# A change to a kernel

A Trainium2 kernel in raw Bass. Each change is traced through the code before it is run; then its result is given, and at the end why.

## The inputs

The reference program's inputs, by name, type and shape:

~~~text
x: float32 [8, 256, 256]
ctx_2048: float32 [8, 64, 256]
itok_Sx4_0_63: int32 [256, 4]
pos_BxS2: int32 [8, 64]
itok_BxS_4096_4607: int32 [8, 256]
L0_attn_Wq: float32 [256, 2048]
L0_attn_Wk: float32 [256, 512]
L0_attn_Wv: float32 [256, 512]
L0_attn_Wo: float32 [2048, 256]
L0_xattn_desc_router: float32 [64, 256]
L0_xattn_W_q: float32 [256, 256]
L0_xattn_b_q: float32 [256]
L0_ffn_router_w: float32 [16, 256]
L0_ffn_expert_bias: float32 [16]
L0_ffn_gate_proj: float32 [16, 256, 224]
L0_ffn_up_proj: float32 [16, 256, 224]
L0_ffn_down_proj: float32 [16, 224, 256]
L1_attn_Wq: float32 [256, 2048]
L1_attn_Wk: float32 [256, 2048]
L1_attn_Wv: float32 [256, 4096]
L1_attn_Wo: float32 [4096, 256]
L1_attn_Wa: float32 [256, 16]
L1_attn_Wb: float32 [256, 16]
L1_attn_qcw: float32 [2048, 4]
L1_attn_qcb: float32 [2048]
L1_attn_kcw: float32 [2048, 4]
L1_attn_kcb: float32 [2048]
L1_attn_vcw: float32 [4096, 4]
L1_attn_vcb: float32 [4096]
L1_xattn_Wq: float32 [2048, 256]
L1_xattn_Wk: float32 [512, 256]
L1_xattn_Wv: float32 [512, 256]
L1_xattn_Wo: float32 [256, 2048]
L1_xattn_q_norm_w: float32 [128]
L1_xattn_k_norm_w: float32 [128]
L1_ffn_gate_weight: float32 [128, 256]
L1_ffn_gate_up_proj: float32 [48, 192, 256]
L1_ffn_down_proj: float32 [48, 256, 96]
L1_ffn_old_to_new: int32 [128]
~~~

## The kernel

This version passes the check below. Parts that the changes do not touch are left out, as marked.

~~~python
from contextlib import ExitStack, contextmanager
import numpy as np
import concourse.bass as bass
from concourse import mybir
F32 = mybir.dt.float32
BF16 = mybir.dt.bfloat16
I32 = mybir.dt.int32
U32 = mybir.dt.uint32
U16 = mybir.dt.uint16
ALU = mybir.AluOpType
ACT = mybir.ActivationFunctionType
AX_X = mybir.AxisListType.X
ds = bass.ds
P = 128
B, S, D = 8, 256, 256
T = B * S
NT = T // P
DC = D // P
TB = S // P
NEG = -1.0e30
LN_EPS = 1e-5
LN_TILES = 4
CTX = 64
HD = 128
H, KVH = 16, 4
G = H // KVH
HALF = HD // 2
class Chain:
    def __init__(self, eng, sem, first):
        self.eng, self.sem, self.first, self.count = eng, sem, first, 0
    def link(self, ins):
        self.count += 1
        ins.then_inc(self.sem, 1)
        self.eng.wait_ge(self.sem, self.first + self.count)
class Core:
    def __init__(self, nc, ins, out, stack):
        self.nc, self.ins, self.out, self.stack = nc, ins, out, stack
        self.ln_calls = 0
        self.attn_calls = 0
        self.phase, self.suffix = None, ""
    def sb(self, name, shape, dt=F32, stack=None):
        return (stack or self.stack).enter_context(self.nc.sbuf_tensor(name, shape, dt))
    def sem(self, name):
        handle = (self.phase or self.stack).enter_context(self.nc.semaphore(name + self.suffix))
        if self.phase:
            self.phase_sems.append(handle)
        return handle
    def lasting_sem(self, name):
        return self.stack.enter_context(self.nc.semaphore(name))
    def sems(self, name):
        return [self.sem(f"{name}{h}") for h in range(2)]
    @contextmanager
    def own_semaphores(self, suffix):
        self.phase, self.phase_sems, self.suffix = ExitStack(), [], suffix
        with self.phase:
            yield
            numbers = sorted(s.num for s in self.phase_sems)
            runs = []
            for n in numbers:
                if runs and runs[-1][-1] == n - 1:
                    runs[-1].append(n)
                else:
                    runs.append([n])
            with self.nc.Block() as block:
                @block.gpsimd
                def _(pool):
                    for r in runs:
                        pool.sem_clear(range(r[0], r[-1] + 1))
        self.phase, self.suffix = None, ""
def load_constants(k):
    nc, ins = k.nc, k.ins
    k.x = k.sb("x", [P, NT, D])
# ... lines 73 to 79 stand in the diff
    k.ln_stats = k.sb("ln_stats", [P, LN_TILES, 6])
    k.ln_mv = k.sb("ln_mv", [P, LN_TILES, 2])
    k.ln_ve = k.sb("ln_ve", [P, LN_TILES])
    k.ln_rstd = k.sb("ln_rstd", [P, LN_TILES])
    k.ln_xn = [k.sb(f"ln_xn{q}", [P, D]) for q in range(LN_TILES)]
    k.ln_chain = k.sem("ln_chain")
    k.ln_var = k.sem("ln_var")
    k.ln_pow = k.sem("ln_pow")
    k.ln_normed = k.sem("ln_normed")
    k.ln_turned = k.sem("ln_turned")
    k.ln_stored = k.sem("ln_stored")
    k.x_loaded = [k.sem(f"x_loaded{i}") for i in range(NT // LN_TILES)]
    k.ident_loaded, k.masks_loaded = k.sem("ident_loaded"), k.sem("masks_loaded")
    made = k.sem("const_made")
    with nc.Block() as block:
        @block.sync
        def _(sp):
            for i in range(NT // LN_TILES):
                t = slice(LN_TILES * i, LN_TILES * (i + 1))
                sp.dma_start(k.x[:, t, :], ins["x"].rearrange("b (t p) d -> p (b t) d", p=P)[:, t, :]).then_inc(k.x_loaded[i], 16)
                if i == 0:
                    sp.dma_start(k.ident[:, :], ins["c_ident"]).then_inc(k.ident_loaded, 16)
        @block.gpsimd
        def _(pool):
            nc.gpsimd.memset(k.mhalf[:, :], -0.5).then_inc(made, 1)
            nc.gpsimd.memset(k.zero[:, :], 0.0).then_inc(made, 1)
            pool.wait_ge(made, 2)
def send_masks(k, sp):
    sp.dma_start(k.identb[:, :], k.ins["c_identb"]).then_inc(k.masks_loaded, 16)
    sp.dma_start(k.causb[:, :], k.ins["c_causb"]).then_inc(k.masks_loaded, 16)
def layernorm(k, rows=None, send=None):
    nc = k.nc
    Q = LN_TILES
    turns = NT // Q
    def xn(i, q):
        return k.ln_xn[q][:, :] if rows is None else rows[:, i * Q + q, :]
    base = k.ln_calls * turns
    k.ln_calls += 1
    first = base == 0
    with nc.Block() as block:
        if send is not None:
            @block.sync
            def _(sp):
                send(sp)
        @block.vector
        def _(dve):
            for i in range(turns):
                if first:
                    dve.wait_ge(k.x_loaded[i], 16)
                for q in range(Q):
                    nc.vector.bn_stats(k.ln_stats[:, q, :], k.x[:, i * Q + q, :]).then_inc(k.ln_chain, 1)
                dve.wait_ge(k.ln_chain, (i + base) * (2 * Q) + Q)
                for q in range(Q):
                    nc.vector.bn_aggr(k.ln_mv[:, q, :], k.ln_stats[:, q, :]).then_inc(k.ln_chain, 1)
                dve.wait_ge(k.ln_chain, (i + base) * (2 * Q) + 2 * Q)
                nc.vector.tensor_scalar(k.ln_ve[:, :], k.ln_mv[:, :, 1], LN_EPS, None, ALU.add).then_inc(k.ln_var, 1)
                dve.wait_ge(k.ln_turned, i + base + 1)
# ... lines 137 to 184 left out
        self.probs_turned = k.sems("probs_turned")
        self.probs_kept_a = k.sems("probs_kept_a")
        self.probs_kept_d = k.sems("probs_kept_d")
        self.mixed = k.sems("mixed")
        self.mix_kept = k.sems("mix_kept")
        self.out_ready = k.sems("out_ready")
        self.out_added = k.sems("out_added")
class AttentionWeights:
    def __init__(self, k, names, st):
        self.loaded = k.sem("at_loaded")
        self.wq = k.sb(f"at{k.attn_calls}_wq", [P, DC, H * HD], F32, st)
        self.wkv = k.sb(f"at{k.attn_calls}_wkv", [P, DC, KVH * 2 * HD], F32, st)
        self.wo = k.sb(f"at{k.attn_calls}_wo", [P, H, D], F32, st)
        self.loads = 3
        self.names = names
    def send(self, k, sp):
        sp.dma_start(self.wq[:, :, :], k.ins[self.names[0]].rearrange("(c p) n -> p c n", p=P)).then_inc(self.loaded, 16)
        sp.dma_start(self.wkv[:, :, :], k.ins[self.names[1]].rearrange("(c p) n -> p c n", p=P)).then_inc(self.loaded, 16)
        sp.dma_start(self.wo[:, :, :], k.ins[self.names[2]].rearrange("(h p) n -> p h n", p=P)).then_inc(self.loaded, 16)
def attention(k, weights, rope, ctx):
    nc = k.nc
    cross = ctx is not None
    scale = float(HD) ** -0.5
    KT = TB + 1 if cross else TB
    NK = S + (CTX if cross else 0)
    krows = [P] * TB + [CTX]
    s = AttentionSemaphores(k)
    chains = k.sems("at_chain")
    wq, wkv, wo = weights.wq, weights.wkv, weights.wo
    with ExitStack() as st:
        def sb(name, shape, dt=F32):
            return k.sb(f"at{k.attn_calls}_{name}", shape, dt, st)
        xb = [sb(f"xb{h}", [P, DC, NK]) for h in range(2)]
        t1 = [sb(f"t1{h}", [P, KT, G + 1, HD]) for h in range(2)]
        t2 = [sb(f"t2{h}", [P, KT, G + 1, HD]) for h in range(2)]
        qT = [sb(f"qT{h}", [P, G, S]) for h in range(2)]
        kT = [sb(f"kT{h}", [P, NK]) for h in range(2)]
        v = [sb(f"v{h}", [P, KT, HD]) for h in range(2)]
        mx = [sb(f"mx{h}", [P, 4]) for h in range(2)]
        nb = [sb(f"nb{h}", [P, 4]) for h in range(2)]
        den = [sb(f"den{h}", [P, 4]) for h in range(2)]
        rden = [sb(f"rden{h}", [P, 4]) for h in range(2)]
        probs = [sb(f"probs{h}", [P, 4, NK]) for h in range(2)]
        shared = [sb(f"shared{h}", [P, max(2 * KT * S, KT * (G + 1) * HD)]) for h in range(2)]
        pT = [b[:, 0:2 * KT * S].rearrange("p (a m s) -> p a m s", a=2, s=S) for b in shared]
        sqs = [b[:, 0:KT * (G + 1) * HD].rearrange("p (t g d) -> p t g d", t=KT, g=G + 1) for b in shared]
        oT = [sb(f"oT{h}", [P, G, S]) for h in range(2)]
        if cross:
            ss = [sb(f"ss{h}", [P, KT, G + 1]) for h in range(2)]
            rs = [sb(f"rs{h}", [P, KT, G + 1]) for h in range(2)]
            esc = [sb(f"esc{h}", [P, TB, G]) for h in range(2)]
        def q_ps(h):
            return k.ps[h][:, 0:TB, :].rearrange("p t (g d) -> p t g d", g=G)
        def kv_ps(h, part):
            return k.ps[h][:, 2, :].rearrange("p (t s d) -> p t s d", t=TB, s=2)[:, :, part, :]
        def ckv_ps(h, part):
            return k.ps[h][0:CTX, 3, part * HD:(part + 1) * HD]
# ... lines 242 to 247 stand in the diff
        def group(u):
            return u // HB
        def turn(u):
            return u % HB
        def schedule(eng, stage):
            stage(0, 0, None)
            stage(1, 0, 0)
            stage(0, 1, 0)
            stage(1, 1, 1)
            with eng.Fori(2, UNITS) as i:
                stage(0, i, i - 1)
                stage(1, i, i)
            stage(0, None, UNITS - 1)
        def wait_before(eng, sem, value):
            if not isinstance(value, int) or value > 0:
                eng.wait_ge(sem, value)
        with nc.Block() as block:
            @block.gpsimd
            def _(pool):
                def take_tokens(h, u):
                    wait_before(pool, s.projected[h], u * 3)
                    xc = nc.gpsimd.tensor_copy(xb[h][:, :, 0:S], k.xnT[:, :, ds(turn(u) * (2 * S) + h * S, S)])
                    if cross:
                        xc = nc.gpsimd.tensor_copy(xb[h][:, :, S:NK], ctx.ctxT[:, :, ds(turn(u) * (2 * CTX) + h * CTX, CTX)])
                    xc.then_inc(s.xb_ready[h], 1)
                def invert_rms(h, u):
                    pool.wait_ge(s.sq_done[h], u + 1)
                    nc.gpsimd.tensor_tensor(rs[h][:, :, :], ss[h][:, :, :],
                                            k.mhalf[:, 0:KT * (G + 1)].rearrange("p (t g) -> p t g", t=KT), ALU.pow)\
                        .then_inc(s.rms_ready[h], 1)
                def stage(h, front, back):
                    if front is not None:
                        take_tokens(h, front)
                        if cross:
                            invert_rms(h, front)
                if cross:
                    for h in range(2):
                        nc.gpsimd.memset(ss[h][:, :, :], 1.0)
                schedule(pool, stage)
            @block.tensor
            def _(pe):
                pe.wait_ge(weights.loaded, 16 * weights.loads)
                def project_q(h, u, t):
                    if t == 0:
                        pe.wait_ge(s.xb_ready[h], u + 1)
                        wait_before(pe, s.out_added[h], u)
                    for c in range(DC):
                        last = nc.tensor.matmul(k.ps[h][:, t, :], xb[h][:, c, t * P:(t + 1) * P],
                                                wq[:, c, ds(group(u) * (G * HD), G * HD)], start=c == 0, stop=c == DC - 1)
                    last.then_inc(s.projected[h], 1)
                def project_kv(h, u, tiles):
                    for t in tiles:
                        o = k.ps[h][0:krows[t], 2 + t // 2, (t % 2) * 2 * HD:(t % 2 + 1) * 2 * HD]
                        for c in range(DC):
                            last = nc.tensor.matmul(o, xb[h][:, c, t * P:t * P + krows[t]],
                                                    wkv[:, c, ds(group(u) * (2 * HD), 2 * HD)],
                                                    start=c == 0, stop=c == DC - 1)
                    if t == KT - 1:
                        last.then_inc(s.projected[h], 1)
                def turn_qk(h, u):
                    pe.wait_ge(s.turned_in[h] if cross else s.summed[h], u + 1)
                    pe.wait_ge(s.v_kept[h], u + 1)
                    for hh in range(G):
                        for t in range(TB):
                            nc.tensor.transpose(slot(h, hh)[:, t * P:(t + 1) * P], t1[h][:, t, hh, :], k.ident[:, :])
                    for t in range(KT):
                        r = krows[t]
                        last = nc.tensor.transpose(k.ps[h][:, 2, t * P:t * P + r], t1[h][0:r, t, G, :],
                                                   k.ident[0:r, 0:r])
                    last.then_inc(s.qk_turned[h], 1)
                def score(h, u, r):
                    if r == 0:
# ... lines 320 to 333 stand in the diff
                    for j in range(KT):
                        w = krows[j]
                        for t in range(TB):
                            if cross or j <= t:
                                last = nc.tensor.transpose(slot(h, (r % 2) * 4 + pieces[j])[0:w, t * P:(t + 1) * P],
                                                           probs[h][:, (r % 2) * TB + t, j * P:j * P + w], k.ident[:, :])
                    last.then_inc(s.probs_turned[h], 1)
                def mix(h, u, r):
                    pe.wait_ge(s.probs_kept_a[h], u * G + (r + 1))
                    pe.wait_ge(s.probs_kept_d[h], u * G + (r + 1))
                    for j in range(KT):
                        w = krows[j]
                        c0 = 0 if cross else j * P
                        last = nc.tensor.matmul(slot(h, (r % 2) * 4 + 3)[:, c0:S], v[h][0:w, j, :],
                                                pT[h][0:w, r % 2, j, c0:S], start=j == 0, stop=j == KT - 1)
                    last.then_inc(s.mixed[h], 1)
                def give(h, u):
                    pe.wait_ge(s.mix_kept[h], u * G + G)
                    for t in range(TB):
                        for hh in range(G):
                            last = nc.tensor.matmul(slot(h, t), oT[h][:, hh, t * P:(t + 1) * P],
                                                    wo[:, ds(group(u) * G + hh, 1), :], start=hh == 0, stop=hh == G - 1)
                    last.then_inc(s.out_ready[h], 1)
                def stage(h, front, back):
                    g = 1 - h
                    if front is not None and cross:
                        project_q(h, front, 0)
                    if back is not None:
                        score(g, back, 0)
                        score(g, back, 1)
                    if front is not None:
                        if not cross:
                            project_q(h, front, 0)
                        project_q(h, front, 1)
                        if early:
                            project_kv(h, front, range(early))
                    if back is not None:
                        turn_probs(g, back, 0)
                        turn_probs(g, back, 1)
                        mix(g, back, 0)
                        mix(g, back, 1)
                        score(g, back, 2)
                        score(g, back, 3)
                    if front is not None:
                        project_kv(h, front, range(early, KT))
                    if back is not None:
                        turn_probs(g, back, 2)
                        turn_probs(g, back, 3)
                        mix(g, back, 2)
                        mix(g, back, 3)
                    if back is not None and cross:
                        give(g, back)
                    if front is not None:
                        turn_qk(h, front)
                    if back is not None and not cross:
                        give(g, back)
                schedule(pe, stage)
            @block.vector
            def _(dve):
                def link(h, u, name, ins_):
                    number = names.index(name)
                    ins_.then_inc(chains[h], 1)
                    dve.wait_ge(chains[h], u * len(names) + (number + 1))
                names = ["max0", "max1", "inv0", "inv1", "max2", "max3", "inv2", "inv3"]
                if cross:
                    names = ["sums"] + names
                def rotate(h, u, part):
                    dve.wait_ge(s.projected[h], u * 3 + (part + 1))
                    cq, sq = rope.q(turn(u), h)
                    ck, sk = rope.k(turn(u), h)
                    q, kk = q_ps(h), kv_ps(h, 0)
                    def each(o1, o2, x, c, sn):
                        nc.vector.tensor_tensor(o1, x, c, ALU.mult)
                        nc.vector.tensor_tensor(o2[..., 0:HALF], x[..., HALF:HD], sn[..., 0:HALF], ALU.mult)
                        return nc.vector.tensor_tensor(o2[..., HALF:HD], x[..., 0:HALF], sn[..., HALF:HD], ALU.mult)
                    if part < TB:
                        t = part
                        each(t1[h][:, t, 0:G, :], t2[h][:, t, 0:G, :], q[:, t],
                             cq[:, t:t + 1, :].to_broadcast([P, G, HD]), sq[:, t:t + 1, :].to_broadcast([P, G, HD]))
                        return
                    last = each(t1[h][:, 0:TB, G, :], t2[h][:, 0:TB, G, :], kk, ck, sk)
                    if cross:
                        cc, sc = rope.c(turn(u), h)
                        last = each(t1[h][0:CTX, TB, G, :], t2[h][0:CTX, TB, G, :], ckv_ps(h, 0), cc, sc)
                    last.then_inc(s.rotated[h], 1)
                def add_halves(h, u):
                    dve.wait_ge(s.rotated[h], u + 1)
                    ad = nc.vector.tensor_tensor(t1[h][:, 0:TB], t1[h][:, 0:TB], t2[h][:, 0:TB], ALU.add)
                    if cross:
                        ad = nc.vector.tensor_tensor(t1[h][0:CTX, TB, G, :], t1[h][0:CTX, TB, G, :],
                                                     t2[h][0:CTX, TB, G, :], ALU.add)
                    ad.then_inc(s.summed[h], 1)
                def rms(h, u):
                    dve.wait_ge(s.projected_sq[h], u + 1)
                    sq = sqs[h]
                    nc.vector.tensor_reduce(ss[h][:, 0:TB, :], sq[:, 0:TB], AX_X, ALU.add)
                    link(h, u, "sums", nc.vector.tensor_reduce(ss[h][0:CTX, TB, G:G + 1], sq[0:CTX, TB, G:G + 1, :], AX_X, ALU.add))
                    nc.vector.tensor_scalar(ss[h][:, 0:TB, :], ss[h][:, 0:TB, :], 1.0 / HD, 1e-6, ALU.mult, ALU.add)
                    nc.vector.tensor_scalar(ss[h][0:CTX, TB, G:G + 1], ss[h][0:CTX, TB, G:G + 1], 1.0 / HD, 1e-6,
                                            ALU.mult, ALU.add).then_inc(s.sq_done[h], 1)
                def rms_keys(h, u):
                    dve.wait_ge(s.rms_ready[h], u + 1)
                    nc.vector.tensor_scalar(esc[h][:, :, :], rs[h][:, 0:TB, 0:G], scale, None, ALU.mult)
                    dve.wait_ge(s.summed[h], u + 1)
                    for t in range(KT):
                        r = krows[t]
                        last = nc.vector.tensor_scalar(t1[h][0:r, t, G, :], t1[h][0:r, t, G, :],
                                                       rs[h][0:r, t, G:G + 1], None, ALU.mult)
                    last.then_inc(s.turned_in[h], 1)
                def row_max(h, u, r):
                    dve.wait_ge(s.scored[h], u * G + (r + 1))
                    b = (r % 2) * TB
                    if cross:
                        link(h, u, f"max{r}", nc.vector.tensor_reduce(mx[h][:, b:b + TB], k.ps[h][:, b:b + TB, 0:NK], AX_X, ALU.max))
                        nc.vector.scalar_tensor_tensor(nb[h][:, b:b + TB], mx[h][:, b:b + TB], -1.0,
# ... lines 449 to 455 stand in the diff
                def norm_probs(h, u, r):
                    dve.wait_ge(s.exp_done[h], u * G + (r + 1))
                    b = (r % 2) * TB
                    link(h, u, f"inv{r}", nc.vector.reciprocal(rden[h][:, b:b + TB], den[h][:, b:b + TB]))
                    for t in range(TB):
                        nk = NK if cross else (t + 1) * P
                        last = nc.vector.tensor_scalar(probs[h][:, b + t, 0:nk], probs[h][:, b + t, 0:nk],
                                                       rden[h][:, b + t:b + t + 1], None, ALU.mult)
                    last.then_inc(s.probs_ready[h], 1)
                def keep_probs(h, u, r):
                    dve.wait_ge(s.probs_turned[h], u * G + (r + 1))
                    piece = slot(h, (r % 2) * 4 + 2)
                    if cross:
                        last = nc.vector.tensor_copy(pT[h][0:CTX, r % 2, TB, :], piece[0:CTX, :])
                    else:
                        last = nc.vector.tensor_copy(pT[h][:, r % 2, 1, P:S], piece[:, P:S])
                    last.then_inc(s.probs_kept_d[h], 1)
                def add_out(h, u):
                    dve.wait_ge(s.out_ready[h], u + 1)
                    xt = k.x[:, ds(turn(u) * (2 * TB) + h * TB, TB), :]
                    nc.vector.tensor_tensor(xt, xt, k.ps[h][:, 0, :].rearrange("p (t d) -> p t d", t=TB),
                                            ALU.add).then_inc(s.out_added[h], 1)
                def stage(h, front, back):
                    g = 1 - h
                    if back is not None:
                        row_max(g, back, 0)
                        row_max(g, back, 1)
                        norm_probs(g, back, 0)
                        norm_probs(g, back, 1)
                        keep_probs(g, back, 0)
                        keep_probs(g, back, 1)
                    if front is not None:
                        rotate(h, front, 0)
                        rotate(h, front, 1)
                    if back is not None:
                        row_max(g, back, 2)
                        row_max(g, back, 3)
                        norm_probs(g, back, 2)
                    if front is not None:
                        rotate(h, front, TB)
                    if back is not None:
                        norm_probs(g, back, 3)
                        keep_probs(g, back, 2)
                        keep_probs(g, back, 3)
                    if front is not None and cross:
                        rms(h, front)
                    if front is not None:
                        add_halves(h, front)
                    if front is not None and cross:
                        rms_keys(h, front)
                    if back is not None:
                        add_out(g, back)
                schedule(dve, stage)
            @block.scalar
            def _(act):
                def keep_v(h, u):
                    act.wait_ge(s.rotated[h], u + 1)
                    if cross:
                        nc.scalar.activation(sqs[h][:, 0:TB, 0:G, :], q_ps(h), ACT.Square)
                        nc.scalar.activation(sqs[h][:, 0:TB, G, :], kv_ps(h, 0), ACT.Square)
                        nc.scalar.activation(sqs[h][0:CTX, TB, G, :], ckv_ps(h, 0), ACT.Square)\
                            .then_inc(s.projected_sq[h], 1)
                        nc.scalar.copy(v[h][0:CTX, TB, :], ckv_ps(h, 1))
                    nc.scalar.copy(v[h][:, 0:TB, :], kv_ps(h, 1)).then_inc(s.v_kept[h], 1)
                def keep_qk(h, u):
                    act.wait_ge(s.qk_turned[h], u + 1)
                    nc.scalar.copy(qT[h][:, :, :], k.ps[h][:, 0:2, :].rearrange("p a (b s) -> p (a b) s", b=2))
                    nc.scalar.copy(kT[h][:, :], k.ps[h][:, 2, 0:NK]).then_inc(s.qk_kept[h], 1)
                def exps(h, u, r):
                    act.wait_ge(s.max_ready[h], u * G + (r + 1))
                    for t in range(TB):
# ... lines 527 to 533 stand in the diff
                    act.wait_ge(s.probs_turned[h], u * G + (r + 1))
                    if cross:
                        last = nc.scalar.copy(pT[h][:, r % 2, 0:TB, :],
                                              k.ps[h][:, (r % 2) * 2, :].rearrange("p (a s) -> p a s", a=TB))
                    else:
                        last = nc.scalar.copy(pT[h][:, r % 2, 0, :], slot(h, (r % 2) * 4))
                    last.then_inc(s.probs_kept_a[h], 1)
                def keep_mix(h, u, r):
                    act.wait_ge(s.mixed[h], u * G + (r + 1))
                    nc.scalar.copy(oT[h][:, r, :], slot(h, (r % 2) * 4 + 3)).then_inc(s.mix_kept[h], 1)
                def stage(h, front, back):
                    g = 1 - h
                    if back is not None:
                        exps(g, back, 0)
                        exps(g, back, 1)
                        keep_probs(g, back, 0)
                        keep_probs(g, back, 1)
                        keep_mix(g, back, 0)
                        keep_mix(g, back, 1)
                        exps(g, back, 2)
                        exps(g, back, 3)
                        keep_probs(g, back, 2)
                    if front is not None:
                        keep_v(h, front)
                    if back is not None:
                        keep_probs(g, back, 3)
                        keep_mix(g, back, 2)
                        keep_mix(g, back, 3)
                    if front is not None:
                        keep_qk(h, front)
                schedule(act, stage)
    k.attn_calls += 1
TOPK_SETS = 2
E0, TOPK0, I0 = 16, 4, 224
IC = I0 // 2
class SetTables:
    def __init__(self, k, st):
        def sb(name, shape, dt=F32):
            return k.sb(f"set_{name}", shape, dt, st)
        self.loaded = k.sem("set_loaded")
        self.wq, self.bq, self.desc = sb("wq", [P, DC, D]), sb("bq", [P, DC]), sb("desc", [P, DC, CTX])
        self.rows = sb("rows", [CTX, B, D])
        self.iota = sb("iota", [P, CTX])
        self.tok_i = sb("tok_i", [P, TB, 4], I32)
    def send(self, k, sp):
        ins = k.ins
        sp.dma_start(self.tok_i[:, :, :], ins["sets"].rearrange("(t p) k -> p t k", p=P)).then_inc(self.loaded, 16)
        sp.dma_start(self.iota[:, :], ins["c_iota"][:, 0:CTX]).then_inc(self.loaded, 16)
        sp.dma_start(self.bq[:, :], ins["w0xb"]).then_inc(self.loaded, 16)
        sp.dma_start(self.wq[:, :, :], ins["w0xq"].rearrange("(c p) n -> p c n", p=P)).then_inc(self.loaded, 16)
        sp.dma_start(self.desc[:, :, :], ins["w0xd"].rearrange("(c p) n -> p c n", p=P)).then_inc(self.loaded, 16)
        sp.dma_start(self.rows[:, :, :], ins["ctx"].rearrange("b n d -> n b d")).then_inc(self.loaded, 16)
def set_attention(k, tables, weights):
    nc, ins = k.nc, k.ins
    scale = float(D) ** -0.5
    turns = B // 2
    loaded, chain = tables.loaded, k.sem("set_chain")
# ... lines 591 to 595 left out
    with ExitStack() as st:
        def sb(name, shape, dt=F32):
            return k.sb(f"set_{name}", shape, dt, st)
        tok = sb("tok", [P, TB, 4])
        mask = sb("mask", [P, TB, CTX])
        qT = [sb(f"qT{h}", [P, DC, S]) for h in range(2)]
# ... lines 602 to 611 left out
        with nc.Block() as block:
# ... lines 613 to 616 left out
            def _(pe):
                pe.wait_ge(loaded, 96)
                for n in range(1, turns + 1):
# ... lines 620 to 628 left out
                    for h in range(2):
                        pe.wait_ge(q_kept[h], n)
                        for t in range(TB):
                            for e in range(DC):
                                last = nc.tensor.matmul(k.ps[h][:, 1, t * CTX:(t + 1) * CTX], qT[h][:, e, t * P:(t + 1) * P],
# ... lines 634 to 648 left out
            def _(act):
                for n in range(1, turns + 1):
                    for h in range(2):
                        act.wait_ge(q_ready[h], n)
                        for e in range(DC):
                            last = nc.scalar.activation(qT[h][:, e, :], k.ps[h][:, 0, e * S:(e + 1) * S], ACT.Identity,
                                                        bias=bq[:, e:e + 1], scale=1.0)
                        last.then_inc(q_kept[h], 1)
                    for h in range(2):
                        act.wait_ge(gap_ready[h], n)
                        nc.scalar.activation(w2[h][:, :], gap[h][:, :], ACT.Exp).then_inc(gap_exp[h], 1)
# ... lines 660 to 663 left out
            def _(dve):
# ... lines 665 to 672 left out
                ch.link(nc.vector.tensor_scalar(mask[:, :, :], mask[:, :, :], 0.5, NEG, ALU.is_lt, ALU.mult))
# ... lines 674 to 710 left out
        def sb(name, shape, dt=F32):
            return k.sb(f"moe_{name}", shape, dt, st)
# ... lines 713 to 738 left out
def routed_experts(k, weights):
# ... lines 740 to 760 left out
    with ExitStack() as st:
        def sb(name, shape, dt=F32):
            return k.sb(f"moe_{name}", shape, dt, st)
# ... lines 764 to 805 left out
        with nc.Block() as block:
# ... lines 807 to 916 left out
            def _(act):
                act.wait_ge(shifted, 1)
                nc.scalar.activation(ex[:, :, :], ex[:, :, :], ACT.Exp).then_inc(exps_done, 1)
# ... lines 920 to 955 left out
            def _(dve):
# ... lines 957 to 990 left out
                ch.link(nc.vector.tensor_reduce(tot[:, :], ex[:, :, :], AX_X, ALU.add))
# ... lines 992 to 1015 left out
                ch.link(nc.vector.tensor_reduce(slot[:, :, :], part[:, :, :, :], AX_X, ALU.add))
# ... lines 1017 to 1029 left out
                ch.link(nc.vector.tensor_reduce(owner[:, :], over[:, :, :], AX_X, ALU.add))
# ... lines 1031 to 1084 left out
def delta_attention(k):
# ... lines 1086 to 1140 left out
    with ExitStack() as st:
        def sb(name, shape, dt=F32):
            return k.sb(f"dl_{name}", shape, dt, st)
# ... lines 1144 to 1159 left out
        nk = [sb(f"nk{h}", [P, TB]) for h in range(2)]
# ... lines 1161 to 1215 left out
        with nc.Block() as block:
# ... lines 1217 to 1492 left out
            def _(act):
                act.wait_ge(gates_abs, 1)
                nc.scalar.activation(zabs[:, :, :], zabs[:, :, :], ACT.Exp, scale=-1.0).then_inc(gates_exp, 1)
# ... lines 1496 to 1519 left out
                def decay(u):
                    h = u.h
                    act.wait_ge(masked[h], u.count(1, 1))
                    for blk, (c0, w) in enumerate(((0, S), (S, P))):
                        last = nc.scalar.activation(dec[h][:, c0:c0 + w], gm[h][:, c0:c0 + w], ACT.Exp,
                                                    bias=ng[h][:, blk:blk + 1], scale=1.0)
                    last.then_inc(decayed[h], 1)
                def scale_v(u):
# ... lines 1528 to 1531 left out
                    for t in range(TB):
                        last = nc.scalar.activation(vs[h][:, u.seq, t, :], bank(h, 3, t * D, (t + 1) * D), ACT.Copy,
                                                    scale=nk[h][:, t:t + 1])
# ... lines 1535 to 1571 left out
            def _(dve):
# ... lines 1573 to 1612 left out
                def scales(u):
# ... lines 1614 to 1617 left out
                    nc.vector.scalar_tensor_tensor(nk[h][:, :], n2[h][:, 0:TB], 0.5, rn[h][:, 0:TB], ALU.mult, ALU.mult)
# ... lines 1619 to 1699 left out
class CrossRope:
# ... lines 1701 to 1720 left out
    def compute(self, k):
# ... lines 1722 to 1724 left out
        with ExitStack() as st:
# ... lines 1726 to 1728 left out
            with nc.Block() as block:
# ... lines 1730 to 1736 left out
                def _(dve):
                    ch = Chain(dve, chain, 0)
                    dve.wait_ge(loaded, 96)
                    for p_i, p_f, a, tu, rr, rh, m, rows in ((pos_i, pos, ang, turns, r, r2, NT, P),
# ... lines 1741 to 1744 left out
                        ch.link(nc.vector.tensor_scalar(tu[:, :, :], a[:, :, :], float(1 / (2 * np.pi)), self.ROUND,
# ... lines 1746 to 1749 left out
                        ch.link(nc.vector.tensor_scalar(rr[:, :, :], a[:, :, :], float(-np.float32(np.pi)),
# ... lines 1751 to 1781 left out
        def sb(name, shape, dt=F32):
            return k.sb(f"sp_{name}", shape, dt, st)
# ... lines 1784 to 1811 left out
def sparse_experts(k, s):
# ... lines 1813 to 1830 left out
    with ExitStack() as st:
        def sb(name, shape, dt=F32):
            return k.sb(f"sp_{name}", shape, dt, st)
# ... lines 1834 to 1869 left out
        with nc.Block() as block:
# ... lines 1871 to 1984 left out
            def _(act):
# ... lines 1986 to 1988 left out
                nc.scalar.activation(ex[:, :, :], ex[:, :, :], ACT.Exp).then_inc(exps_done, 1)
# ... lines 1990 to 2018 left out
            def _(dve):
# ... lines 2020 to 2032 left out
                ch.link(nc.vector.tensor_scalar(neg[:, :], k.ps[1][:, 2, DC * EK:(DC + 1) * EK], 0.5, NEG, ALU.is_lt, ALU.mult))
# ... lines 2034 to 2042 left out
                for i in range(NT):
                    last = nc.vector.match_replace(out=left[:, i, :], in_to_replace=best[:, i, :], in_values=lg[:, i, :],
                                                   imm_value=2 * NEG)
# ... lines 2046 to 2049 left out
                nc.vector.tensor_scalar(scan[0][:, PAD:PAD + NT, :], left[:, :, :], 2 * NEG, None, ALU.is_equal)
                ch.link(nc.vector.tensor_scalar(m[:, :, :], left[:, :, :], 2 * NEG, None, ALU.is_equal))
# ... lines 2052 to 2057 left out
                ch.link(nc.vector.tensor_reduce(tot[:, :], ex[:, :, :], AX_X, ALU.add))
# ... lines 2059 to 2105 left out
                    xt = k.x[:, NP * c:NP * c + NP, :]
                    nc.vector.tensor_tensor(xt, xt, s.rows[:, NP * c:NP * c + NP, 0:D], ALU.add).then_inc(joined, 1)
class SelfRope:
    def __init__(self, k, stack):
        self.cos = k.sb("rope_cos", [P, TB, HD], F32, stack)
        self.sin = k.sb("rope_sin", [P, TB, HD], F32, stack)
        self.loaded = k.sem("rope_loaded")
    def send(self, k, sp):
        for t, name in ((self.cos, "c_cos"), (self.sin, "c_sin")):
            sp.dma_start(t[:, :, :], k.ins[name].rearrange("(t p) d -> p t d", p=P)).then_inc(self.loaded, 16)
    def q(self, p, h):
        return self.cos[:, :, :], self.sin[:, :, :]
    def k(self, p, h):
        return self.cos[:, :, :], self.sin[:, :, :]
def build(nc, ins, out):
    with ExitStack() as stack:
        k = Core(nc, ins, out, stack)
        load_constants(k)
        with ExitStack() as st, k.own_semaphores("_0"):
            rope = SelfRope(k, st)
            weights = AttentionWeights(k, ("w0q", "w0kv", "w0o"), st)
            def send(sp):
                rope.send(k, sp)
                send_masks(k, sp)
                weights.send(k, sp)
                sp.wait_ge(rope.loaded, 32)
                sp.wait_ge(k.masks_loaded, 32)
            layernorm(k, send=send)
            attention(k, weights, rope, None)
        with ExitStack() as st, k.own_semaphores("_m"):
            weights = ExpertWeights(k, st)
            with ExitStack() as st2:
                tables = SetTables(k, st2)
                layernorm(k, send=lambda sp: tables.send(k, sp))
                set_attention(k, tables, weights)
            routed_experts(k, weights)
        with k.own_semaphores(""):
            delta_attention(k)
        with ExitStack() as st, k.own_semaphores("_1"):
            weights = AttentionWeights(k, ("w1xq", "w1xkv", "w1xo"), st)
            rope = CrossRope(k, st)
            with ExitStack() as st2:
                rope.take_inputs(k, st2)
                def send(sp):
                    rope.send(k, sp)
                    weights.send(k, sp)
                    sp.wait_ge(rope.loaded, 96)
                layernorm(k, send=send)
                rope.compute(k)
            attention(k, weights, rope, rope)
        with ExitStack() as st, k.own_semaphores(""):
            s = SparseWeights(k, st)
            layernorm(k, s.rows[:, :, 0:D], lambda sp: s.send(k, sp))
            sparse_experts(k, s)
def constants():
    c = {}
# ... lines 2162 to 2168 stand in the diff
    c["c_cos"] = np.concatenate([co, co], 1).astype(np.float32)
    c["c_sin"] = np.concatenate([-si, si], 1).astype(np.float32)
    c["c_iota"] = np.broadcast_to(np.arange(P, dtype=np.float32), (P, P))
    j, i = np.arange(P)[:, None], np.arange(P)[None, :]
    c["c_pidx"] = np.arange(P, dtype=np.float32).reshape(P, 1)
    c["c_inv"] = np.broadcast_to(inv, (P, HALF))
    c["c_onesb"] = np.ones((P, P)).astype(bf)
    c["c_trib"] = (j < i).astype(bf)
    c["c_ones"] = np.ones((P, P), np.float32)
    c["c_tri"] = (j <= i).astype(np.float32)
    c["c_maskadd"] = np.where(i < j, NEG, 0.0).astype(np.float32)
    r, q = np.arange(32)[:, None], np.arange(32)[None, :]
    c["c_invmask"] = np.broadcast_to(np.where(q > r, -1.0, 0.0).astype(np.float32), (64, 32, 32))
    return c
def heads_kv(wk, wv):
    return np.stack([wk.reshape(D, KVH, HD), wv.reshape(D, KVH, HD)], 2).reshape(D, -1)
def kernel(**inputs):
    import concourse.bacc as bacc
    from concourse.bass_utils import run_bass_kernel_spmd as run
    a = {n: np.asarray(v) for n, v in inputs.items()}
    arrays = {"x": a["x"]}
    arrays["w0q"] = a["L0_attn_Wq"]
    arrays["w0kv"] = heads_kv(a["L0_attn_Wk"], a["L0_attn_Wv"])
    arrays["w0o"] = a["L0_attn_Wo"]
    arrays["w0xq"] = a["L0_xattn_W_q"].T
    arrays["w0xb"] = a["L0_xattn_b_q"].reshape(DC, P).T
    arrays["w0xd"] = a["L0_xattn_desc_router"].T
    arrays["ctx"] = a["ctx_2048"]
    arrays["sets"] = a["itok_Sx4_0_63"]
    arrays["w0r"] = a["L0_ffn_router_w"].T
    arrays["w0rb"] = a["L0_ffn_expert_bias"]
    arrays["w0gu"] = np.concatenate([a["L0_ffn_gate_proj"], a["L0_ffn_up_proj"]], 2)
    arrays["w0d"] = a["L0_ffn_down_proj"]
    by_head = lambda m, w: np.moveaxis(m.reshape(m.shape[0], HK, w), 1, 0)
    arrays["w1kqv"] = np.concatenate([by_head(a["L1_attn_Wk"], P), by_head(a["L1_attn_Wq"], P),
                                      by_head(a["L1_attn_Wv"], VE)], 2)
    arrays["w1o"] = a["L1_attn_Wo"].reshape(HK, VE, D)
    arrays["w1ab"] = np.concatenate([a["L1_attn_Wa"], a["L1_attn_Wb"]], 1)
    feats = lambda kf, qf, vf: np.moveaxis(np.concatenate(
        [kf.reshape(HK, 1, P, -1), qf.reshape(HK, 1, P, -1), vf.reshape(HK, 2, P, -1)], 1), 2, 1)
    arrays["w1t"] = np.concatenate([feats(a["L1_attn_kcw"], a["L1_attn_qcw"], a["L1_attn_vcw"]),
                                    feats(a["L1_attn_kcb"], a["L1_attn_qcb"], a["L1_attn_vcb"])], 3)
    arrays["w1xq"] = a["L1_xattn_Wq"].T
    arrays["w1xkv"] = heads_kv(a["L1_xattn_Wk"].T, a["L1_xattn_Wv"].T)
    arrays["w1xo"] = a["L1_xattn_Wo"].T
    arrays["w1xqn"], arrays["w1xkn"] = a["L1_xattn_q_norm_w"], a["L1_xattn_k_norm_w"]
    arrays["ctxT"] = a["ctx_2048"].reshape(B * CTX, D).T
    arrays["pos"] = a["itok_BxS_4096_4607"].reshape(NT, P).T
    arrays["cpos"] = a["pos_BxS2"].T
    arrays["w1rT"] = a["L1_ffn_gate_weight"]
    arrays["w1gu"] = np.moveaxis(a["L1_ffn_gate_up_proj"], 2, 1)
    arrays["w1d"] = np.moveaxis(a["L1_ffn_down_proj"], 2, 1)
    arrays["o2n"] = a["L1_ffn_old_to_new"]
    arrays.update(constants())
    nc = bacc.Bacc("TRN2", target_bir_lowering=False, num_devices=1)
    ins = {}
    for n, v in arrays.items():
        arrays[n] = np.ascontiguousarray(v)
# ... lines 2227 to 2231 left out
~~~

## The check

Each version is built for the chip and then run in the instruction-level simulator with its race detector on. The run must end, and the outputs must be finite and agree with the reference within bounds. A version can fail by a data race, a semaphore race, a deadlock, NaN or inf, wrong values, a read of memory that it has not written, or a refusal by the build. The simulator fills memory that was never written with NaN and refuses most reads of bytes that still belong to an earlier tile. The race detector takes semaphore waits and drains, with what follows from them, as order. Queue order serves between TensorE's matmuls and transposes, except in the row-tile case below; on another engine it does not order a compute instruction's write after an earlier compute instruction's read, whatever the distance. It also counts as data races, when nothing orders them, two engines on one PSUM bank and 32-partition quadrant, reads included; two matmuls from different row tiles of one tiling mode into one bank and quadrant; and two Pool instructions in which different Q7 cores both read or both write the same 16 partitions, the cores being counted from each operand's start partition. A wait on an engine's compute instruction covers its earlier compute instructions. Most reads of SBUF or PSUM bytes last written under another tensor's name are refused, padding included.

## Change 1, to the kernel above

~~~diff
--- before.py
+++ after.py
@@ -73,7 +73,7 @@
     k.xnT = k.sb("xnT", [P, DC, T])
     k.ident = k.sb("ident", [P, P])
     k.identb = k.sb("identb", [P, P], BF16)
-    k.causb = k.sb("causb", [P, P], BF16)
+    k.causb = k.sb("causb", [P, P + S], BF16)
     k.mhalf = k.sb("mhalf", [P, 16])
     k.zero = k.sb("zero", [P, D + EK])
     k.ps = [k.stack.enter_context(nc.psum_tensor(f"ps{h}", [P, 4, 512], F32)) for h in range(2)]
@@ -242,6 +242,12 @@
         def slot(h, m):
             return k.ps[h][:, m // 2, (m % 2) * S:(m % 2) * S + S]
         pieces = (0, 1, 2) if cross else (0, 2)
+        def seen(t):
+            return NK if cross else (t + 1) * P
+        def scores(h, r, t):
+            if cross:
+                return k.ps[h][:, (r % 2) * TB + t, 0:NK]
+            return k.ps[h][:, (r % 2) * TB, t * P:t * P + seen(t)]
         UNITS = KVH * B // 2
         HB = B // 2
         early = 1 if cross else 0
@@ -320,14 +326,11 @@
                         pe.wait_ge(s.qk_kept[h], u + 1)
                     elif r > 1:
                         pe.wait_ge(s.mix_kept[h], u * G + (r - 1))
+                    if not cross:
+                        nc.tensor.matmul(k.ps[h][:, (r % 2) * TB, 0:P + S], k.identb[:, :], k.causb[:, :], start=True, stop=False)
                     for t in range(TB):
-                        nk = NK if cross else (t + 1) * P
-                        o = k.ps[h][:, (r % 2) * TB + t, :]
-                        last = nc.tensor.matmul(o[:, 0:nk], qT[h][:, r, t * P:(t + 1) * P],
-                                                kT[h][:, 0:nk], start=True, stop=cross)
-                        if not cross:
-                            last = nc.tensor.matmul(o[:, t * P:nk], k.identb[:, :],
-                                                    k.causb[:, :], start=False, stop=True)
+                        last = nc.tensor.matmul(scores(h, r, t), qT[h][:, r, t * P:(t + 1) * P],
+                                                kT[h][:, 0:seen(t)], start=cross, stop=cross or t == TB - 1)
                     last.then_inc(s.scored[h], 1)
                 def turn_probs(h, u, r):
                     pe.wait_ge(s.probs_ready[h], u * G + (r + 1))
@@ -449,7 +452,7 @@
                                                        esc[h][:, :, r], ALU.mult, ALU.mult).then_inc(s.max_ready[h], 1)
                     else:
                         for t in range(TB):
-                            last = nc.vector.tensor_reduce(mx[h][:, b + t:b + t + 1], k.ps[h][:, b + t, 0:(t + 1) * P], AX_X, ALU.max)
+                            last = nc.vector.tensor_reduce(mx[h][:, b + t:b + t + 1], scores(h, r, t), AX_X, ALU.max)
                         link(h, u, f"max{r}", last)
                         nc.vector.tensor_scalar(nb[h][:, b:b + TB], mx[h][:, b:b + TB], -scale, None, ALU.mult)\
                             .then_inc(s.max_ready[h], 1)
@@ -527,7 +530,7 @@
                         m = (r % 2) * TB + t
                         nk = NK if cross else (t + 1) * P
                         sc = esc[h][:, t, r:r + 1] if cross else scale
-                        last = nc.scalar.activation(probs[h][:, m, 0:nk], k.ps[h][:, m, 0:nk], ACT.Exp,
+                        last = nc.scalar.activation(probs[h][:, m, 0:nk], scores(h, r, t), ACT.Exp,
                                                     bias=nb[h][:, m:m + 1], scale=sc, accum_out=den[h][:, m:m + 1])
                     last.then_inc(s.exp_done[h], 1)
                 def keep_probs(h, u, r):
@@ -2162,7 +2165,8 @@
     c["c_ident"] = np.eye(P, dtype=np.float32)
     bf = mybir.dt.np(BF16)
     c["c_identb"] = np.eye(P).astype(bf)
-    c["c_causb"] = np.triu(np.full((P, P), NEG), 1).astype(bf)
+    above = np.triu(np.full((P, P), NEG), 1)
+    c["c_causb"] = np.concatenate([above, np.zeros((P, P)), above], 1).astype(bf)
     inv = (np.float32(1.0) / np.float32(10000.0) ** (np.arange(0, HD, 2, dtype=np.float32) / np.float32(HD))).astype(np.float32)
     ang = (np.arange(S, dtype=np.float32)[:, None] * inv[None, :]).astype(np.float32)
     co, si = np.cos(ang), np.sin(ang)
~~~

### Trace

1. The hunks in order.
 - Constants: `k.causb` grows from [128, 128] to [128, 384] bf16, 256 to 768 bytes per partition.
 - `seen(t)` and `scores(h, r, t)` are added. Self-attention scores move from banks (r%2)*2 + t to the single bank (r%2)*2, at columns t*128 : t*128 + seen(t).
 - `score`: one mask matmul of 384 columns comes first, with `start=True`; the score matmuls then take `start=cross`, `stop=cross or t == TB - 1`.
 - `row_max`: the self branch reads `scores(h, r, t)`.
 - `exps`: the input becomes `scores(h, r, t)`.
 - `constants`: `c_causb` becomes three joined 128-column blocks.
 No semaphore is added or removed.

2. Shapes. For t=0, seen is 128 and the columns are 0:128. For t=1, seen is 256 and the columns are 128:384. The regions are disjoint and end where the mask ends, since P + S = 384. 384 fp32 are 1536 bytes, inside one 2048-byte bank. The key operand `kT[h][:, 0:seen(t)]` is 128 or 256 wide, matching each output. In `exps`, `nk` is (t + 1) * P, the same 128 and 256, so the `probs` output matches its input.

3. Mask contents. `above` is `np.triu(..., 1)`, NEG where column exceeds row. Identity times mask gives the mask row by row. Columns 0:128 cover queries 0..127 against keys 0..127: `above`. Columns 128:256 cover queries 128..255 against keys 0..127: zeros. Columns 256:384 cover the same queries against keys 128..255: `above`. All three blocks are right. Products of 0 and NEG stay finite because -1e30 fits bf16's range.

4. Who writes the wider `causb` first? `sp.dma_start(k.causb[:, :], k.ins["c_causb"])` takes the whole tile; the source is [128, 384] after `np.concatenate(..., 1).astype(bf)`. `sp.wait_ge(k.masks_loaded, 32)` stands in the `layernorm` block before `attention`, so all 384 columns have landed under that name. The full count of both DMAs is waited on: 16 + 16.

5. Does the accumulation still add? The Trainium skill's PSUM page says a first matmul clears the written bits over the whole 2 KiB bank on the quadrants it writes, then sets its columns' bits. The mask matmul writes 128 partitions by columns 0:384, so those bits are set. The t=0 matmul has `start=False` and adds on columns 0:128; the t=1 matmul adds on 128:384. Neither clears, so putting two regions in one bank costs nothing here. A `start=True` on t=1 would have cleared bits but touched only its own columns; it does not occur.

6. Can another first matmul get into the bank between mask and scores? The three instructions are adjacent in `score`, on one engine, and the page says matmuls start and complete in program order. `project_q` and the other front work use `k.ps[h]` while score uses `k.ps[g]`, a different tensor. The next `score(g, back, 1)` uses bank 2. No clear intrudes.

7. Is the stop flag a fault? Columns 0:128 get their last matmul with `stop=False`. The same page states that the last flag has no observable effect. The old code, for t=1, also ended columns 0:128 with a `stop=False` matmul, as its mask covered only 128:256, and those columns were read. The t=1 matmul of the new group does carry `stop=True`. Closed for values.

8. Numeric order. Formerly score + NEG, now NEG + score; both round to about -1e30 in fp32. Unmasked columns start from 0 and gain the score. The row maximum includes the diagonal, always unmasked, so exp gets a finite bias and masked entries give 0.

9. Banks before the mask write. For r=0, `pe.wait_ge(s.qk_kept[h], u + 1)` comes before the mask matmul; ACT's copies of banks 0, 1 and 2 carry that increment or precede it. For r=1, bank 2 held transposed keys, read by the copy with the increment. For r=2, bank 0 was last written by `turn_probs` 0 (slot 0) and read by ACT's `keep_probs`; the wait is `mix_kept` at u*4 + 1, and `mix` 0 waited on `probs_kept_a` and `probs_kept_d`. For r=3, bank 2 has the same chain at u*4 + 2. The mask matmul stands after the whole if/elif, so no write precedes its wait. For u=0, u=5 and the last unit 15 only the base changes: 0, 20, 60.

10. Readers against writers in the shared bank. `scored` is raised only by the t=1 matmul, and `row_max` waits u*4 + r + 1, so DVE never reads bank 0 while t=1 is written. Both reductions are covered by `link(h, u, f"max{r}", last)` before `max_ready`; ACT's two reads of that bank follow `max_ready`. During ACT's reads for r=0, DVE may be in `row_max` 1 on bank 2: a different bank. Then `exp_done`, `norm_probs`, `probs_ready` precede `turn_probs`, which writes banks 0 and 1. This closes the conflict that packing two tiles per bank might raise.

11. Banks 1 and 3 lose their score writes. Does anything depend on those? In DVE's `keep_probs`, slot 2 (bank 1, columns 0:256) is read only at P:S, written by the j=1, t=1 transpose. Slot 3 is written by `mix` with `start=j == 0` over 256 columns. Reuse for r=2 still follows `mix_kept` through score 2, scored, max, exp and `probs_ready`. `give` writes bank 0 after `mix_kept` u*4 + 4. Nothing reads the dropped data.

12. Cross path. `scores` returns bank (r%2)*2 + t, columns 0:320, with `start=True, stop=True`, as earlier; no mask is issued, and `row_max`'s cross branch is unchanged. Operands are legal: bf16 by bf16, 384 moving columns under 512, and the fp32 score operands are as they were.

13. Space grows 512 bytes per partition for the kernel's life. The phases' totals include left-out tables, so no sum can be formed; the self-attention phase visible here is far below the limit.

14. Weighing: no fault survived. The riskiest new access is the t=1 accumulation in the bank shared with t=0, closed by the single `start=True` mask matmul covering 0:384 and the `scored` increment on the last matmul. The forecast is a pass; left-out space in other phases is the residual doubt.

Verdict before the run: it passes the check (chance of passing: 90 in 100).

### Result

The version passed the check. It also gave the right result on a Trainium2 chip.

## Why change 1 passed

A near version was refused by the build:

~~~text
AssertionError: matmul output free dimension mismatch: expected 384 (rhs free dimension), but got 128
  line 396, in _: schedule(pe, stage)
  line 260, in schedule: stage(1, 0, 0)
  line 368, in stage: score(g, back, 0)
  line 335, in score: last = nc.tensor.matmul(o[:, t * P:nk], k.identb[:, :],
~~~

From that version to this one:

~~~diff
--- before.py
+++ after.py
@@ -327,12 +327,9 @@
                     elif r > 1:
                         pe.wait_ge(s.mix_kept[h], u * G + (r - 1))
+                    if not cross:
+                        nc.tensor.matmul(k.ps[h][:, (r % 2) * TB, 0:P + S], k.identb[:, :], k.causb[:, :], start=True, stop=False)
                     for t in range(TB):
-                        nk = NK if cross else (t + 1) * P
-                        o = k.ps[h][:, (r % 2) * TB + t, :]
-                        last = nc.tensor.matmul(o[:, 0:nk], qT[h][:, r, t * P:(t + 1) * P],
-                                                kT[h][:, 0:nk], start=True, stop=cross)
-                        if not cross:
-                            last = nc.tensor.matmul(o[:, t * P:nk], k.identb[:, :],
-                                                    k.causb[:, :], start=False, stop=True)
+                        last = nc.tensor.matmul(scores(h, r, t), qT[h][:, r, t * P:(t + 1) * P],
+                                                kT[h][:, 0:seen(t)], start=cross, stop=cross or t == TB - 1)
                     last.then_inc(s.scored[h], 1)
                 def turn_probs(h, u, r):
~~~

The change could most easily have broken where the wider mask meets its output. `k.causb` now holds 384 columns, so an instruction that passes `k.causb[:, :]` must write 384 columns.

The near version kept the old loop. Its mask matmul wrote `o[:, t * P:nk]`, which at t=0 is 0:128. The build refused it, "expected 384 (rhs free dimension), but got 128", at `score(g, back, 0)`. That message states the rule: output and moving widths must agree.

The new line writes `k.ps[h][:, (r % 2) * TB, 0:P + S]`, and P + S = 128 + 256 = 384, or 1536 bytes of a 2048-byte bank.

The second risk is accumulation. The Trainium skill's PSUM page says a first matmul clears written bits over the whole bank on its quadrants, and later ones add where the bit is set. Only the mask matmul has `start=True`; the score matmuls take `start=cross`, False here, and cover 0:128 and 128:384, both inside the mask's columns. The near version kept the old flag order, but the build refused it, so no run shown here tests that order with the wider mask.

`row_max` waits on `scored`, raised after t=1, and `exps` waits on `max_ready`, which follows from it, so neither reads the shared bank while t=1 is written.

The trace in hindsight. The forecast was right. Step 2 gave the widths: 128 and 256 score columns, ending at 384, where the mask ends. Step 12 checked only that 384 is under 512, which the near version also meets; no step states that the mask matmul's output and moving widths must agree, the rule that the near version breaks. Steps 5 and 6 decided the accumulation: one clear per bank, then two adds, adjacent on TensorE. Steps 9 and 10 closed bank reuse and reading order; the bases 0, 20 and 60 recount correctly for u = 0, 5 and 15.

Step 13 rested on left-out tables; its growth of 768 - 256 = 512 bytes is right, but "far below the limit" was given without a sum. The passing build settles that space doubt. The separate chip result settles that the values come out right there.

To carry over. When a constant mask is widened so that one matmul seeds several score regions of one PSUM bank, check that every matmul using it writes the same number of columns, and that only this first one clears the bank's written bits before the score matmuls add.
